# Transformer block: normalised attention with softclamp plus low-rank-adjusted feed-forward, batched

A Trainium2 kernel in raw Bass, and a series of changes to it. Each change is traced through the code, then its result is given.

The kernel walks a pipeline of steps in which one step loads, transposes, projects, attends and finishes different batches at once. Each compute engine runs a fixed slot table (`TENSOR_STEPS`, `SCALAR_STEPS`, `VECTOR_STEPS`, `POOL_STEPS`), and the last number of a three-part task tells how many batches ahead it works. The tensor engine fills three rotating `ps_aux` banks plus `ps_scores`, `ps_o` and `ps_y`, while the vector engine writes normalised head pairs into the single bank `ps_n`. The scalar and vector engines split each pair into a high and a low half in `halves16`, from which the sync engine's transposing DMAs fill `heads_T`. All order between engines comes from counted semaphores, whose targets are mostly computed from batch, pair and slot numbers.

## The inputs

The reference program's inputs, by name, type and shape:

~~~text
L0_attn_tokens: float32 [32, 256, 128]
L0_attn_norm_w: float32 [128]
L0_attn_Wq: float32 [128, 1024]
L0_attn_Wkv: float32 [128, 2048]
L0_attn_Wo: float32 [1024, 128]
L0_attn_q_gamma: float32 [16, 64]
L0_attn_k_gamma: float32 [16, 64]
L0_ffn_W1: float32 [512, 128]
L0_ffn_b1: float32 [512]
L0_ffn_W2: float32 [128, 512]
L0_ffn_b2: float32 [128]
L0_ffn_scale: float32 []
~~~

## The kernel

This version passes the check below. Parts that the changes do not touch are left out, as marked.

~~~python
from contextlib import ExitStack
import concourse.bass as bass
from concourse import mybir
F32 = mybir.dt.float32
F32R = mybir.dt.float32r
BF16 = mybir.dt.bfloat16
F16 = mybir.dt.float16
I32 = mybir.dt.int32
ALU = mybir.AluOpType
ACT = mybir.ActivationFunctionType
AX_X = mybir.AxisListType.X
P = 128
HEADS = 16
DH = 64
PAIRS = HEADS // 2
HIDDEN = 512
HC = HIDDEN // P
RANK = 4
BLOCK = 32
ROWS = 2 * BLOCK + 2 * RANK
SOFTCLAMP = 50.0
LN_EPS = 1e-5
RMS_EPS = 2.0 ** -23
NORM2_MIN = 1e-24
RSQRT_SEED = float(0x5F3759DF - (1 << 22) - (1 << 30))
LIFT = 4.1588830833596715
AUX_BANKS = 3
TENSOR_STEPS = [
    [("scores",), ("values",), ("k", 2, 1), ("k", 3, 1), ("oT", 0, -1)],
    [("scores",), ("values",), ("xT", 0, 2), ("low", 0, 0), ("y", 2), ("oT", 1, -1), ("y", 2)],
    [("scores",), ("values",), ("oT", 2, -1), ("low", 1, 0), ("y", 2), ("oT", 3, -1), ("y", 2)],
    [("scores",), ("values",), ("hid", 0, 0), ("hid", 1, 0), ("y", 3)],
    [("scores",), ("values",), ("q", 0, 2), ("q", 1, 2), ("y", 4)],
    [("scores",), ("values",), ("v", 0, 1), ("v", 1, 1), ("y", 4)],
# ... lines 35 to 37 left out
AUX = [(s, *task) for s, tasks in enumerate(TENSOR_STEPS) for task in tasks if len(task) == 3]
assert len(AUX) % AUX_BANKS == 0
PER_BATCH = {"xT": 1, "q": 4, "k": 4, "v": 4, "oT": 4, "low": 2, "hid": 2}
STAGE = {3: "load", 2: "turn", 1: "front", 0: "attn", -1: "back"}
SCORE_BANKS = 2
RING = 2
VALUES_LAG = 2
SCALAR_STEPS = [
    [("half", 3), ("tanh",), ("q", 3, 1), ("exp",), ("k", 2, 1), ("k", 3, 1)],
    [("half", 3), ("tanh",), ("oT", 0, -1), ("exp",), ("xT", 0, 2)],
    [("half", 3), ("tanh",), ("oT", 1, -1), ("exp",), ("oT", 2, -1)],
    [("half", 3), ("tanh",), ("oT", 3, -1), ("exp",), ("half", 4), ("hid", 0, 0), ("hid", 1, 0)],
    [("tanh",), ("exp",), ("q", 0, 2)],
    [("half", 3), ("tanh",), ("q", 1, 2), ("exp",), ("v", 0, 1), ("v", 1, 1)],
    [("half", 3), ("tanh",), ("exp",), ("k", 0, 2), ("k", 1, 2), ("v", 2, 1)],
    [("half", 3), ("tanh",), ("v", 3, 1), ("exp",), ("q", 2, 2)],
]
VECTOR_STEPS = [
    [("halves", 3), ("q", 2, 1), ("divide",), ("q", 3, 1), ("normalise",), ("result",), ("sum", 4, 1)],
    [("halves", 3), ("divide",), ("normalise",), ("sum", 5, 1), ("sum", 6, 1), ("xT", 0, 2), ("low", 0, 0)],
    [("halves", 3), ("divide",), ("normalise",), ("sum", 7, 1), ("seed", 0), ("seed", 1), ("low", 1, 0)],
    [("halves", 3), ("divide",), ("newton", 0), ("normalise",), ("newton", 1), ("newton", 2), ("newton", 3), ("newton", 4),
     ("halves", 4)],
    [("divide",), ("newton", 5), ("newton", 6), ("newton", 7), ("newton", 8), ("normalise",), ("norm_stats",),
     ("q", 0, 2)],
    [("halves", 3), ("divide",), ("normalise",), ("q", 1, 2), ("sum", 0, 2), ("v", 0, 1)],
    [("halves", 3), ("v", 1, 1), ("divide",), ("normalise",), ("sum", 1, 2), ("v", 2, 1)],
    [("halves", 3), ("divide",), ("normalise",), ("v", 3, 1), ("sum", 2, 2), ("sum", 3, 2)],
]
POOL_STEPS = [
    [("lo",)],
    [("square", 2, 1), ("square", 3, 1), ("lo",)],
    [("bias",), ("lo",)],
    [("select",), ("lo",)],
# ... lines 72 to 76 left out
NORMALISE_LEAD = 4
SELECT_SLOT = 0
STORE_SLOT = 2
class Step:
    def __init__(self, half, odd, stages):
        self.half, self.odd, self.stages = half, odd, stages
        self.number = None if not isinstance(half, int) else 2 * half + odd
    def batch(self, ahead):
        m = self.odd + ahead
        return 2 * self.half + m, m % 2, self.half + m // 2
def stages_of(n, batches):
    out = set()
    if 0 <= n < batches:
# ... lines 90 to 103 left out
def block_kernel(nc, tokens, norm_w, wq, wkv, wo, q_gamma, k_gamma, w1, b1, w2, b2, scale, out):
    batches, seq, dim = tokens.shape
    TT = seq // P
    assert dim == P and TT == 2 and wq.shape[1] == HEADS * DH and w1.shape[0] == HIDDEN and batches % 2 == 0
    QK = 2 * HEADS * DH
    QKV = QK + HEADS * DH
    with ExitStack() as ctx:
        def sb(name, shape, dt=F32):
            return ctx.enter_context(nc.sbuf_tensor(name, shape, dt))
        def sem(name):
            return ctx.enter_context(nc.semaphore(name))
        ps_scores = ctx.enter_context(nc.psum_tensor("ps_scores", [P, SCORE_BANKS, 512], F32))
        ps_o = ctx.enter_context(nc.psum_tensor("ps_o", [P, 512], F32))
        ps_aux = ctx.enter_context(nc.psum_tensor("ps_aux", [P, AUX_BANKS, 512], F32))
        ps_n = ctx.enter_context(nc.psum_tensor("ps_n", [P, 512], F32))
        ps_y = ctx.enter_context(nc.psum_tensor("ps_y", [P, 512], F32))
# ... lines 120 to 204 left out
        norm2_made = sem("norm2_made")
        seed_made = sem("seed_made")
        newton_step = sem("newton_step")
        q_scaled = sem("q_scaled")
        qk_normed = sem("qk_normed")
        scores_done = sem("scores_done")
# ... lines 211 to 215 left out
        o_normed = sem("o_normed")
        aux_filled = {k: sem(f"{k}_filled") for k in PER_BATCH}
        xT_split = sem("xT_split")
        xnT_copied = sem("xnT_copied")
        k_copied = sem("k_copied")
        v_hi_made = sem("v_hi_made")
        v_split = sem("v_split")
        half_hi_made = sem("half_hi_made")
        half_lo_made = sem("half_lo_made")
        heads_turned = [sem(f"heads_turned{c}") for c in range(4)]
        oT_copied = sem("oT_copied")
        sel_copied = sem("sel_copied")
        low_made = sem("low_made")
        weff_made = sem("weff_made")
        gelu_done = sem("gelu_done")
        y_filled = sem("y_filled")
        xb2_made = sem("xb2_made")
        y_added = sem("y_added")
        AUX_READ = {"xT": (xT_split, 1), "q": (q_scaled, 1), "k": (k_copied, 1),
                    "v": (v_split, 1),
                    "oT": (oT_copied, 1), "low": (weff_made, 1), "hid": (gelu_done, 2)}
        def wait(eng, s, value):
            if isinstance(value, int) and value <= 0:
                return
            eng.wait_ge(s, value)
        def wait_bank(eng, st, index):
            for back in range(1, 3 * len(AUX)):
                i = index - back * AUX_BANKS
                rounds, j = i // len(AUX), i % len(AUX)
                if rounds < -1:
                    return
                _, kind, k, ahead = AUX[j]
                if STAGE[ahead] in (st.stages if rounds == 0 else st.before):
                    s, per = AUX_READ[kind]
                    wait(eng, s, per * PER_BATCH[kind] * st.batch(ahead + rounds)[0] + per * (k + 1))
                    return
        def aux_index(kind, k):
            return [(what, n) for _, what, n, _ in AUX].index((kind, k))
        def bank_of(kind, k):
            i = aux_index(kind, k)
            return ps_aux[:, i % AUX_BANKS, :]
        def pair_of(st, slot, lag):
            ahead, pair = (0, slot - lag) if slot >= lag else (-1, slot - lag + PAIRS)
            there = "attn" if ahead == 0 else "back"
            return (ahead, pair) if there in st.stages else None
        def pair_of_qk(par, pair):
            return qk[:, par].rearrange("p t (j n) -> p (t j) n", j=2)[:, :, pair * P:(pair + 1) * P]
        def ahead_of(st, slot, lead):
            ahead, pair = (slot + lead) // PAIRS, (slot + lead) % PAIRS
            return (ahead, pair) if STAGE[ahead] in st.stages else None
        def run_all(eng, run):
            for n in range(-2, batches + 2):
                st = Step(n // 2, n % 2, stages_of(n, batches))
                st.before = stages_of(n - 1, batches)
                run(st)
        block = ctx.enter_context(nc.Block())
        @block.sync
        def _(sp):
            def x_of(b):
                return tokens[bass.ds(b, 1)].rearrange("o (t p) d -> p (o t) d", p=P)
# ... lines 276 to 290 left out
            def load_rows(st):
                b, par, _ = st.batch(1)
                normed, used = [v if isinstance(v, int) else sp.to_reg(v) for v in (b + 1, 3 * b)]
                sp.wait_ge(xn_made, normed)
                if isinstance(b, int) and b == 0:
                    sp.wait_ge(rows_cleared, 1)
                wait(sp, sel_copied, used)
                for j in range(2):
                    for at in range(0, ROWS, BLOCK):
                        sp.dma_start(sel_raw[at:at + 2 * RANK, j], xn[1 + j:4 * RANK + j:2, par, 0])\
                            .then_inc(rows_loaded, 16)
            def turn_heads(st, ahead, pair):
                b, _, _ = st.batch(ahead)
                wait(sp, scores_done, 2 * PAIRS * (b - 1) + 2 * pair + 2)
                for half, made in enumerate((half_hi_made, half_lo_made)):
                    sp.wait_ge(made, PAIRS * b + pair + 1)
                    sp.dma_start(heads_T[:, half, pair].rearrange("p t j n -> p (t j) n"),
                                 halves16[:, pair % 4, half].rearrange("p a n -> p (a n)"),
                                 transpose=True).then_inc(heads_turned[pair % 4], 16)
            def run(st):
# ... lines 311 to 319 left out
                for s in range(PAIRS):
# ... lines 321 to 323 left out
                    if turned:
                        turn_heads(st, *turned)
                    if "store" in st.stages and s == STORE_SLOT:
                        b, par, _ = st.batch(-2)
                        wait(sp, y_added, b + 1)
# ... lines 329 to 331 left out
            for par in range(2):
                sp.wait_ge(y_stored[par], 16 * (batches // 2))
        @block.tensor
        def _(pe):
            def mm3(o, hi_l, lo_l, hi_r, lo_r, last=True):
                pe.matmul(o, hi_l, hi_r, start=True, stop=False)
                pe.matmul(o, hi_l, lo_r, start=False, stop=False)
                return pe.matmul(o, lo_l, hi_r, start=False, stop=last)
            pe.wait_ge(ffn_loaded, 16 * 3)
            pe.wait_ge(ident_made, 2)
            for c in range(HC):
                pe.transpose(ps_scores[:, 0, c * P:(c + 1) * P], w1_raw[:, c], ident[:])
            for c in range(HC):
                pe.transpose(ps_scores[:, 1, c * P:(c + 1) * P], w2_raw[:, c * P:(c + 1) * P], ident[:])
            pe.transpose(ps_o[:, 0:HC], b1_raw[:], ident[0:HC, 0:HC]).then_inc(ffn_turned, 1)
            def aux(st, i, kind, k, ahead):
                wait_bank(pe, st, i)
                bank = ps_aux[:, i % AUX_BANKS, :]
                b, par, _ = st.batch(ahead)
                done = aux_filled[kind]
                if kind == "xT":
                    wait(pe, xn_made, b + 1)
                    for t in range(TT):
                        pe.transpose(bank[:, t * P:(t + 1) * P], xh[:, t], ident[:])
                    for t in range(TT):
                        ins = pe.transpose(bank[:, seq + t * P:seq + (t + 1) * P], xn[:, par, t], ident[:])
                elif kind in ("q", "k"):
                    t, c = k // 2, k % 2 + (0 if kind == "q" else 2)
                    if kind == "q" and k == 0:
                        if isinstance(b, int) and b == 0:
                            pe.wait_ge(w_split, 3)
                        wait(pe, xT_split, b + 1)
                    tok, col = slice(t * P, (t + 1) * P), slice(c * 512, (c + 1) * 512)
                    ins = mm3(bank, xhT_hi[:, par, tok], xhT_lo[:, par, tok], w_hi[:, col], w_lo[:, col])
                elif kind == "v":
                    t, c = k // 2, k % 2
                    tok, col = slice(t * P, (t + 1) * P), slice(QK + c * 512, QK + (c + 1) * 512)
                    ins = mm3(bank, xhT_hi[:, par, tok], xhT_lo[:, par, tok], w_hi[:, col], w_lo[:, col])
                elif kind == "oT":
                    wait(pe, o_normed, PAIRS * b + 2 * k + 2)
                    for j in range(2):
                        for t in range(TT):
                            at = (2 * k + j) * P
                            ins = pe.transpose(bank[:, (j * TT + t) * P:(j * TT + t + 1) * P],
                                               o_sb[:, par, t, at:at + P], ident[:])
                elif kind == "low":
                    wait(pe, low_made, 2 * b + k + 1)
                    rows = low1[:].rearrange("p a b -> p (a b)") if k == 0 else low2[:].rearrange("p a b c -> p (a b c)")
                    ins = pe.matmul(bank, sel_rows[:, 1, :], rows, start=True, stop=True)
                elif kind == "hid":
                    if k == 0:
                        wait(pe, weff_made, 2 * b + 1)
                    for j in range(2):
                        ins = pe.matmul(bank[:, j * seq:(j + 1) * seq], w1_eff[:, 2 * k + j], xnT[:, b % 3],
                                        start=True, stop=True)
                ins.then_inc(done, 1)
            def scores(st, pair):
                b, par, _ = st.batch(0)
# ... lines 390 to 392 left out
                for t in range(TT):
                    for i, (left, right) in enumerate(((hi, hi), (lo, hi), (hi, lo))):
                        for odd in range(2):
                            rows = slice(DH * odd, DH * odd + DH)
                            ins = pe.matmul(ps_scores[:, odd, t * seq:(t + 1) * seq],
                                            heads_T[rows, left, pair, t, k], heads_T[rows, right, pair, :, q],
                                            start=(i == 0), stop=(i == 2))
                            if t == TT - 1 and i == 2:
                                ins.then_inc(scores_done, 1)
            def values(st, s, ahead, pair):
                b, par, _ = st.batch(ahead)
                if pair == 0:
                    wait(pe, v_split, 4 * b + 4)
                wait(pe, lo_made, PAIRS * b + pair + 1)
                wait(pe, o_normed, PAIRS * b + pair)
                n = st.batch(0)[0]
                wait(pe, qk_normed, min(PAIRS * n + s - 1 + NORMALISE_LEAD + 1, PAIRS * batches))
                if s == 3:
                    wait(pe, seed_made, min(2 * (n + 2), 2 * batches))
                if s in (4, 5):
                    wait(pe, newton_step, min(9 * (n + 2) - (4 if s == 4 else 0), 9 * batches))
                buf = pair % RING
                for j in range(2):
                    h = 2 * pair + j
                    hi = probs[:, buf, j].bitcast(BF16)[:, 1::2]
                    for t in range(TT):
                        at = (t * 2 + j) * (DH + 1)
                        full = ps_o[:, at:at + DH + 1]
                        for u in range(TT):
                            col = slice(u * seq + t * P, u * seq + (t + 1) * P)
                            pe.matmul(full, hi[:, col], v_hi[:, par, u, h], start=(u == 0), stop=False)
                            pe.matmul(full[:, 0:DH], hi[:, col], v_lo[:, par, u, h], start=False, stop=False)
                            ins = pe.matmul(full, probs_lo[:, buf, j, col], v_hi[:, par, u, h],
                                            start=False, stop=(u == TT - 1))
                ins.then_inc(attended, 1)
            def result(st, first, count):
                b, par, _ = st.batch(-1)
                n = HC + PAIRS
                for j in range(first, first + count):
                    t, i = j // n, j % n
                    tok, pair = slice(t * P, (t + 1) * P), i - HC
                    o = ps_y[:, tok]
                    if j == 0:
                        wait(pe, gelu_done, 4 * b + 4)
                        wait(pe, y_added, b)
                    if t == 0 and pair >= 0 and pair % 2 == 0:
                        wait(pe, oT_copied, 4 * b + pair // 2 + 1)
                    if pair < 0:
                        ins = pe.matmul(o, hid[:, par, i, tok], w2_eff[:, par, i], start=(i == 0), stop=False)
                    else:
                        ins = pe.matmul(o, oT[:, pair, tok], wo_sb[:, pair], start=False, stop=(i == n - 1))
                if first + count == TT * n:
                    ins.then_inc(y_filled, 1)
            def run(st):
                if st.number == 0:
# ... lines 448 to 466 left out
        def _(act):
            def tanh(st, pair):
                b, _, _ = st.batch(0)
                wait(act, scores_done, 2 * PAIRS * b + 2 * pair + 2)
                wait(act, probs_done, PAIRS * b + pair)
                nc.scalar.activation(clamped[:].rearrange("p j n -> p (j n)"),
                                     ps_scores[:].rearrange("p j n -> p (j n)"), ACT.Tanh).then_inc(clamp_done, 1)
            def exp(st, pair):
                b, _, _ = st.batch(0)
                wait(act, clamp_done, PAIRS * b + pair + 1)
                wait(act, attended, PAIRS * b + pair + 1 - RING)
                nc.scalar.activation(probs[:, pair % RING].rearrange("p j n -> p (j n)"),
                                     clamped[:].rearrange("p j n -> p (j n)"), ACT.Exp, bias=LIFT,
                                     scale=SOFTCLAMP * DH ** -0.5).then_inc(probs_done, 1)
            def half(st, ahead, pair):
                b, _, _ = st.batch(ahead)
                act.wait_ge(qk_normed, PAIRS * b + pair + 1)
                wait(act, heads_turned[pair % 4], 32 * ((PAIRS * b + pair) // 4))
                nc.scalar.copy(halves16[:, pair % 4, 0].rearrange("p a n -> p (a n)"), ps_n[:]).then_inc(half_hi_made, 1)
            def aux(st, kind, k, ahead):
                b, par, _ = st.batch(ahead)
                bank = bank_of(kind, k)
                act.wait_ge(aux_filled[kind], PER_BATCH[kind] * b + k + 1)
                if kind == "xT":
                    nc.scalar.copy(xhT_hi[:, par], bank[:, 0:seq])
                    nc.scalar.copy(xnT[:, b % 3], bank[:, seq:2 * seq]).then_inc(xnT_copied, 1)
                elif kind == "q":
                    wait(act, norm2_made, 8 * (b - 1) + 4 * (k // 2) + k % 2 + 1)
                    nc.scalar.activation(sq_q[:, k], bank, ACT.Square).then_inc(q_squared, 1)
                elif kind == "k":
                    if k == 0:
                        wait(act, qk_normed, PAIRS * (b - 1))
                    t, c = k // 2, 2 + k % 2
                    nc.scalar.copy(qk[:, par, t, c * 512:(c + 1) * 512], bank).then_inc(k_copied, 1)
                elif kind == "v":
                    if k == 0:
                        wait(act, attended, PAIRS * (b - 1))
                    t, c = k // 2, k % 2
                    nc.scalar.copy(v_hi[:, par, t, 8 * c:8 * c + 8, 0:DH],
                                   bank.rearrange("p (h d) -> p h d", d=DH)).then_inc(v_hi_made, 1)
                elif kind == "oT":
                    nc.scalar.copy(oT[:, 2 * k:2 * k + 2], bank.rearrange("p (j t) -> p j t", j=2))\
                        .then_inc(oT_copied, 1)
                elif kind == "hid":
                    for j in range(2):
                        c = 2 * k + j
                        nc.scalar.activation(hid[:, par, c], bank[:, j * seq:(j + 1) * seq], ACT.Gelu,
                                             bias=b1_col[:, c:c + 1]).then_inc(gelu_done, 1)
            def run(st):
                for s in range(PAIRS):
                    for what, *k in SCALAR_STEPS[s]:
                        if what == "tanh":
                            if "attn" in st.stages:
                                tanh(st, s)
                        elif what == "exp":
                            if "attn" in st.stages:
                                exp(st, s)
                        elif what == "half":
                            normed = ahead_of(st, s, *k)
                            if normed:
                                half(st, *normed)
                        elif STAGE[k[1]] in st.stages:
                            aux(st, what, *k)
            for c in range(3):
                part = slice(c * HEADS * DH, (c + 1) * HEADS * DH)
                act.wait_ge(w_scaled, c + 1)
                nc.scalar.copy(w_hi[:, part], w_raw[:, part]).then_inc(w_hi_made, 1)
            act.wait_ge(ffn_turned, 1)
            nc.scalar.copy(b1_col[:], ps_o[:, 0:HC]).then_inc(ffn_copied, 1)
            nc.scalar.copy(w1T[:].rearrange("p a b -> p (a b)"), ps_scores[:, 0]).then_inc(ffn_copied, 1)
            nc.scalar.copy(w2T[:].rearrange("p a b -> p (a b)"), ps_scores[:, 1]).then_inc(ffn_copied, 1)
            act.wait_ge(ffn_copied, 3)
            run_all(act, run)
        @block.vector
        def _(dve):
            v = nc.vector
            v.memset(v_hi[:, :, :, :, DH:DH + 1], 1.0)
            def norm_stats(st, ahead):
                b, par, half = st.batch(ahead)
                dve.wait_ge(x_loaded[par], 16 * (half + 1))
                for t in range(TT):
                    v.bn_stats(stats[:, t], x_in[:, par, t]).then_inc(stats_made, 1)
            def norm_var(st, ahead):
                b, _, _ = st.batch(ahead)
                dve.wait_ge(stats_made, 2 * b + 2)
                wait(dve, xn_made, b)
                v.memset(scratch[:], 0.0)
                for t in range(TT):
                    v.bn_aggr(mean_var[:, t], stats[:, t]).then_inc(meanvar_made, 1)
            def xT_lo(st, bank):
                b, par, _ = st.batch(2)
                dve.wait_ge(xnT_copied, b + 1)
                v.tensor_tensor(xhT_lo[:, par], bank[:, 0:seq], xhT_hi[:, par].bitcast(F32), ALU.subtract).then_inc(xT_split, 1)
            def sum_squares(st, k, ahead):
                b, _, _ = st.batch(ahead)
                t, c = k // 4, k % 4
                if c < 2:
                    squares = sq_q[:, 2 * t + c]
                    dve.wait_ge(q_squared, 4 * b + 2 * t + c + 1)
                else:
                    squares = sq_k[:, c - 2]
                    dve.wait_ge(k_squared, 4 * b + 2 * t + c - 1)
                v.tensor_reduce(norm2[:, 8 * k:8 * k + 8], squares.rearrange("p (h d) -> p h d", d=DH),
                                AX_X, ALU.add).then_inc(norm2_made, 1)
            def seed(st, k):
                b, _, _ = st.batch(1)
                if k == 0:
                    dve.wait_ge(norm2_made, 8 * b + 8)
                    wait(dve, newton_step, 9 * b)
                    v.tensor_scalar(minus_half_norm2, norm2[:], NORM2_MIN, -0.5, ALU.max, ALU.mult)\
                        .then_inc(seed_made, 1)
                else:
                    dve.wait_ge(seed_made, 2 * b + 1)
                    v.tensor_scalar(newton_r[:].bitcast(I32), minus_half_norm2.bitcast(I32), -0.5, RSQRT_SEED,
                                    ALU.mult, ALU.add).then_inc(seed_made, 1)
            def newton(st, k):
                b, _, _ = st.batch(1)
                if k == 0:
                    dve.wait_ge(seed_made, 2 * b + 2)
                wait(dve, newton_step, 9 * b + k)
                if k % 3 == 0:
# ... lines 588 to 590 left out
                else:
                    if k == 8:
                        wait(dve, qk_normed, PAIRS * b)
                    v.scalar_tensor_tensor(rnorm if k == 8 else newton_r[:], newton_a, 1.5, newton_r[:],
                                           ALU.add, ALU.mult).then_inc(newton_step, 1)
            def normalise(st, ahead, pair):
                b, par, _ = st.batch(ahead)
                if pair == 0:
                    dve.wait_ge(newton_step, 9 * b + 9)
                    dve.wait_ge(q_scaled, 4 * b + 4)
                    dve.wait_ge(k_copied, 4 * b + 4)
                wait(dve, half_lo_made, PAIRS * b + pair)
                r = rnorm.rearrange("p (a h) -> p a h", h=HEADS)[:, :, 2 * pair:2 * pair + 2]
                v.tensor_tensor(ps_n[:].rearrange("p (a h d) -> p a h d", h=2, d=DH),
                                pair_of_qk(par, pair).rearrange("p a (h d) -> p a h d", d=DH),
                                r.unsqueeze(3).to_broadcast([P, 2 * TT, 2, DH]), ALU.mult).then_inc(qk_normed, 1)
            def halves(st, ahead, pair):
                b, _, _ = st.batch(ahead)
                dve.wait_ge(half_hi_made, PAIRS * b + pair + 1)
                v.tensor_tensor(halves16[:, pair % 4, 1].rearrange("p a n -> p (a n)"), ps_n[:],
                                halves16[:, pair % 4, 0].rearrange("p a n -> p (a n)"), ALU.subtract)\
                    .then_inc(half_lo_made, 1)
            def divide(st, ahead, pair):
                b, par, _ = st.batch(ahead)
                got = ps_o[:, 0:4 * (DH + 1)].rearrange("p (a d) -> p a d", d=DH + 1)
                dve.wait_ge(attended, PAIRS * b + pair + 1)
                v.reciprocal(rden[:, pair % 2], got[:, :, DH]).then_inc(rden_made, 1)
                dve.wait_ge(rden_made, PAIRS * b + pair + 1)
                if pair == 0:
                    wait(dve, aux_filled["oT"], 4 * (b - 1))
                v.tensor_tensor(o_sb[:, par, :, pair * P:(pair + 1) * P].rearrange("p t (j d) -> p t j d", d=DH),
                                got[:, :, 0:DH].rearrange("p (t j) d -> p t j d", j=2),
                                rden[:, pair % 2].rearrange("p (t j) -> p t j", j=2).unsqueeze(3)
                                .to_broadcast([P, TT, 2, DH]), ALU.mult).then_inc(o_normed, 1)
            def result(st):
                b, par, half = st.batch(-2)
                dve.wait_ge(y_filled, b + 1)
                dve.wait_ge(xb2_made, b + 1)
                wait(dve, y_stored[par], 16 * half)
                v.tensor_tensor(y_sb[:, par].rearrange("p t d -> p (t d)"), ps_y[:, 0:seq],
                                x_b2[:].rearrange("p t d -> p (t d)"), ALU.add).then_inc(y_added, 1)
            def aux(st, kind, k, ahead):
                b, par, _ = st.batch(ahead)
                bank = bank_of(kind, k)
                if kind == "xT":
                    xT_lo(st, bank)
                elif kind == "q":
                    dve.wait_ge(q_squared, 4 * b + k + 1)
                    if k == 0:
                        wait(dve, qk_normed, PAIRS * (b - 1))
                    t, c = k // 2, k % 2
                    v.tensor_tensor(qk[:, par, t, c * 512:(c + 1) * 512], bank, g_bc[:, c * 512:(c + 1) * 512],
                                    ALU.mult).then_inc(q_scaled, 1)
                elif kind == "v":
                    dve.wait_ge(v_hi_made, 4 * b + k + 1)
                    t, c = k // 2, k % 2
                    v.tensor_tensor(v_lo[:, par, t, 8 * c:8 * c + 8], bank.rearrange("p (h d) -> p h d", d=DH),
                                    v_hi[:, par, t, 8 * c:8 * c + 8, 0:DH], ALU.subtract).then_inc(v_split, 1)
                elif kind == "low":
                    dve.wait_ge(aux_filled["low"], 2 * b + k + 1)
                    if k == 1:
                        wait(dve, y_filled, b - 1)
                    o, base = (w1_eff[:], w1T) if k == 0 else (w2_eff[:, par], w2T)
                    v.scalar_tensor_tensor(o, bank.rearrange("p (c n) -> p c n", c=HC), scale_col[:, 0:1], base[:],
                                           ALU.mult, ALU.add)\
                        .then_inc(weff_made, 1)
            def product_of_scales():
                dve.wait_ge(gammas_loaded, 16 * 2)
                v.tensor_scalar(g_raw, g_raw, 1.0, None, ALU.add).then_inc(gammas_made, 1)
                dve.wait_ge(gammas_made, 1)
                v.scalar_tensor_tensor(g_bc[:], g_raw[:, 0], DH / SOFTCLAMP, g_raw[:, 1],
                                       ALU.mult, ALU.mult).then_inc(gammas_made, 1)
            def run(st):
                if st.number == 0:
                    dve.wait_ge(consts_loaded, 16 * 3)
                for s in range(PAIRS):
                    for what, *k in VECTOR_STEPS[s]:
                        if what == "divide":
                            late = pair_of(st, s, VALUES_LAG)
                            if late:
                                divide(st, *late)
                        elif what == "result":
                            if "store" in st.stages:
                                result(st)
                        elif what == "halves":
                            normed = ahead_of(st, s, *k)
                            if normed:
                                halves(st, *normed)
                        elif what == "normalise":
                            now = ahead_of(st, s, NORMALISE_LEAD)
                            if now:
                                normalise(st, *now)
                        elif what == "seed":
                            if "front" in st.stages:
                                seed(st, *k)
                        elif what == "newton":
                            if "front" in st.stages:
                                newton(st, *k)
                        elif what == "norm_stats":
                            if "load" in st.stages:
                                norm_stats(st, 3)
                                norm_var(st, 3)
                        elif STAGE[k[1]] in st.stages:
                            if what == "sum":
                                sum_squares(st, *k)
                            else:
# ... lines 697 to 715 left out
        def _(pool):
            g = nc.gpsimd
            def norm_rstd(st, ahead):
                b, _, _ = st.batch(ahead)
                pool.wait_ge(meanvar_made, 2 * b + 2)
                wait(pool, rstd_made, b)
                g.tensor_scalar(var_eps[:, 0], mean_var[:, :, 1], LN_EPS, None, ALU.add).then_inc(vareps_made, 1)
                g.tensor_scalar(var_eps[:, 1], mean_var[:, :, 1], 1.0 + RMS_EPS, RMS_EPS * LN_EPS,
                                ALU.mult, ALU.add).then_inc(vareps_made, 1)
                pool.wait_ge(vareps_made, 2 * b + 2)
                wait(pool, xn_made, b)
                g.tensor_tensor(rstd[:].rearrange("p a b -> p (a b)"), var_eps[:].rearrange("p a b -> p (a b)"),
                                minus_half[:], ALU.pow).then_inc(rstd_made, 1)
            def norm_apply(st, ahead):
                b, par, _ = st.batch(ahead)
                pool.wait_ge(rstd_made, b + 1)
                wait(pool, aux_filled["xT"], b)
                wait(pool, rows_loaded, 16 * 6 * (b - 1))
                g.tensor_tensor(x_mid[:], x_in[:, par], mean_var[:, :, 0:1].to_broadcast([P, TT, P]), ALU.subtract)\
                    .then_inc(mid_made, 1)
                pool.wait_ge(mid_made, b + 1)
                g.tensor_tensor(xn[:, par], x_mid[:], rstd[:, 0].unsqueeze(2).to_broadcast([P, TT, P]), ALU.mult)
                g.tensor_tensor(xh[:], x_mid[:], rstd[:, 1].unsqueeze(2).to_broadcast([P, TT, P]), ALU.mult)\
                    .then_inc(xn_made, 1)
            def select(st):
                b, _, _ = st.batch(1)
                pool.wait_ge(rows_loaded, 16 * 6 * (b + 1))
                wait(pool, aux_filled["low"], 2 * b)
                g.tensor_copy(sel_rows[:], sel_raw[:]).then_inc(sel_copied, 1)
                pool.wait_ge(sel_copied, 3 * b + 1)
# ... lines 746 to 762 left out
            g.memset(mask2[:], 0.0)
            g.memset(ident[:], 0.0).then_inc(ident_made, 1)
            pool.wait_ge(ident_made, 1)
            g.affine_select(out=ident[:], in_=ident[:], compare_op=ALU.not_equal, fill=1.0, base=0,
# ... lines 767 to 778 left out
            def square(st, k, ahead):
                b, par, _ = st.batch(ahead)
                t, c = k // 2, 2 + k % 2
                part = qk[:, par, t, c * 512:(c + 1) * 512]
                pool.wait_ge(k_copied, 4 * b + k + 1)
                wait(pool, norm2_made, 8 * b + 4 * t + c - 3)
                g.tensor_tensor(sq_k[:, k % 2], part, part, ALU.mult).then_inc(k_squared, 1)
            def lo_part(st, pair):
                b, _, _ = st.batch(0)
                buf = pair % RING
                pool.wait_ge(probs_done, PAIRS * b + pair + 1)
                g.tensor_tensor(probs_lo[:, buf].rearrange("p j n -> p (j n)"), probs[:, buf].rearrange("p j n -> p (j n)"),
                                probs[:, buf].rearrange("p j n -> p (j n)").bitcast(BF16)[:, 1::2],
                                ALU.subtract).then_inc(lo_made, 1)
            def add_bias(st):
                b, par, half = st.batch(-1)
                pool.wait_ge(res_loaded[par], 16 * (half + 1))
                wait(pool, y_added, b)
                g.tensor_tensor(x_b2[:], x_res[:, par], b2_bc[:].unsqueeze(1).to_broadcast([P, TT, P]),
                                ALU.add).then_inc(xb2_made, 1)
# ... lines 799 to 822 left out
_INS = ["L0_attn_tokens", "L0_attn_norm_w", "L0_attn_Wq", "L0_attn_Wkv", "L0_attn_Wo", "L0_attn_q_gamma",
        "L0_attn_k_gamma", "L0_ffn_W1", "L0_ffn_b1", "L0_ffn_W2", "L0_ffn_b2", "L0_ffn_scale"]
def kernel(**inputs):
# ... lines 826 to 831 left out
    for name in _INS:
# ... lines 833 to 836 left out
        args.append(nc.dram_tensor(f"in_{name}_dram", a.shape, _mybir.dt.from_np(a.dtype), kind="ExternalInput").ap())
    shape = tuple(inputs["L0_attn_tokens"].shape)
    out = nc.dram_tensor("out_0_dram", shape, _mybir.dt.float32, kind="ExternalOutput").ap()
# ... lines 840 to 843 left out
~~~

## The check

Each version is built for the chip and then run in the instruction-level simulator with its race detector on. The run must end, and the outputs must be finite and agree with the reference within bounds. A version can fail by a data race (a PSUM bank conflict among them), a semaphore race, a deadlock, NaN or inf, wrong values, a read of memory that it has not written, or a refusal by the build. The simulator fills memory that was never written with NaN and refuses most reads of bytes that still belong to an earlier tile.

## Change 1, to the kernel above

~~~diff
--- before.py
+++ after.py
@@ -487,9 +487,11 @@
                 b, par, _ = st.batch(ahead)
                 bank = bank_of(kind, k)
                 act.wait_ge(aux_filled[kind], PER_BATCH[kind] * b + k + 1)
+                if kind == "v" and k == 0:
+                    act.wait_ge(rstd_made, b + 1)
                 if kind == "xT":
                     nc.scalar.copy(xhT_hi[:, par], bank[:, 0:seq])
-                    nc.scalar.copy(xnT[:, b % 3], bank[:, seq:2 * seq]).then_inc(xnT_copied, 1)
+                    nc.scalar.copy(xnT[:, b % 3], bank[:, 0:seq]).then_inc(xnT_copied, 1)
                 elif kind == "q":
                     wait(act, norm2_made, 8 * (b - 1) + 4 * (k // 2) + k % 2 + 1)
                     nc.scalar.activation(sq_q[:, k], bank, ACT.Square).then_inc(q_squared, 1)
~~~

The scalar engine now waits for `rstd_made` to reach `b + 1` before its first `v` copy, and fills `xnT` from `bank[:, 0:seq]` in place of `bank[:, seq:2 * seq]`. Two things are to be checked: whether `bank[:, 0:seq]` holds the transposed tokens that the `hid` matmuls need in `xnT`, and whether `rstd_made` reaches `b + 1` without depending on scalar work queued behind that wait.

`TT == 2` makes `seq` 256: the `xT` bank takes the transposes of `xh` in columns 0 to 255 and those of `xn` in 256 to 511. `norm_apply` makes both from one `x_mid`, `xn` with `rstd[:, 0]` and `xh` with `rstd[:, 1]`. Their `var_eps` rows are `var` plus 1e-5, and `var` times 1 + 2^-23 plus a term near 1e-12. At variance 1 the results differ by 5 parts in a million, at 0.01 by 5 in ten thousand. So, as long as the tokens' variance is far above 1e-5, `xnT` gets nearly the same normalised tokens in the needed layout, and `xnT_copied` still rides on that copy.

The pool raises `rstd_made` once per batch. `norm_apply` of batch `b` waits for it at `b + 1` before raising `xn_made`, and the tensor `xT` task waits for `xn_made` at `b + 1`. The scalar `("xT", 0, 2)` task of batch `b` waits for that fill in slot 1 of step `b - 2`. `("v", 0, 1)` of batch `b` comes later in the same queue, in slot 5 of step `b - 1`, so the added wait is already met when reached.

Verdict: it passes the check.

Result: the version passed the check.

## Change 2, to the kernel above

~~~diff
--- before.py
+++ after.py
@@ -522,7 +522,7 @@
                             if "attn" in st.stages:
                                 exp(st, s)
                         elif what == "half":
-                            normed = ahead_of(st, s, *k)
+                            normed = ahead_of(st, s, NORMALISE_LEAD - 1)
                             if normed:
                                 half(st, *normed)
                         elif STAGE[k[1]] in st.stages:
~~~

Every `half` entry of `SCALAR_STEPS` now takes its pair from a lead of `NORMALISE_LEAD - 1`, whatever number the entry carries. Two things are to be checked: whether each pair's high half is copied from `ps_n` into `halves16[:, pair % 4, 0]` before `half_hi_made` counts it, and whether every `half` call is ordered against `normalise` writing `ps_n` and `turn_heads` reading `halves16`.

Slot 3 of `SCALAR_STEPS` opens with `("half", 3)`, which is pair 6, and holds `("half", 4)` after `exp`, whose pair was 7. At lead 3 the later entry is pair 6 again. It writes `halves16[:, 2, 0]` a second time and raises `half_hi_made` to 8b + 8, so the count claims a pair 7 copy that was never made.

The repeated call waits for `qk_normed` at 8b + 7 and for `heads_turned[2]` at 32 in batch 0. Pair 6's first copy already met both. Meanwhile `halves` for pair 6 on the vector engine starts once `half_hi_made` reaches 7 and reads `ps_n`; it signals through `half_lo_made`, which `half` does not wait for. The `attended` wait of `exp` reaches back, through `values` at `s == 3`, to the second `seed` in vector slot 2, queued ahead of that `halves`. So a scalar and a vector read of the whole `ps_n` bank stand unordered, a collision under the Trainium skill's "PSUM — Partial Sum Buffer" page.

The call is equally unordered against pair 7's `normalise` writing `ps_n`, but that is queued behind pair 6's `halves`.

Verdict: it fails with a data race.

Result: the version failed with a data race.

~~~text
PsumBankConflict: PSUM bank conflict (core 0): Activation READ(ps_n) and the earlier DVE READ(ps_n) both use PSUM bank 6, partitions 0-31, and nothing orders them: the earlier instruction is DVE instruction #86 and engine Activation is only synchronized with DVE instructions through #84. Two engines may not access one 2048-byte PSUM bank within the same 32-partition quadrant at the same time, reads included and whether or not their bytes overlap (here partitions 0-127 on DVE and 0-127 on Activation): the bank is one single-ported RAM per partition and the hardware does not arbitrate. On trn2 the NEFF runs to completion and NRT reports TRAINIUM_NC_ERROR_TYPE_PSUM_COLLISION (NRT_EXEC_COMPLETED_WITH_ERR, code 1004), a colliding read can return corrupted data and a colliding Activation or DVE write is mostly dropped; measured for every pairing of a PE write, an Activation read or write and a DVE read or write in one block, clean across quadrants and across banks. Order the two with a semaphore wait, or put them on different banks. (neuron-cc's scheduler fences such pairs, in a pass concourse does not run; Tile serializes the accesses to each PSUM bank.)
[cut]
~~~

## Change 3, to the kernel above

~~~diff
--- before.py
+++ after.py
@@ -53,7 +53,7 @@
     [("half", 3), ("tanh",), ("v", 3, 1), ("exp",), ("q", 2, 2)],
 ]
 VECTOR_STEPS = [
-    [("halves", 3), ("q", 2, 1), ("divide",), ("q", 3, 1), ("normalise",), ("result",), ("sum", 4, 1)],
+    [("halves", 3), ("q", 2, 1), ("q", 3, 1), ("divide",), ("normalise",), ("result",), ("sum", 4, 1)],
     [("halves", 3), ("divide",), ("normalise",), ("sum", 5, 1), ("sum", 6, 1), ("xT", 0, 2), ("low", 0, 0)],
     [("halves", 3), ("divide",), ("normalise",), ("sum", 7, 1), ("seed", 0), ("seed", 1), ("low", 1, 0)],
     [("halves", 3), ("divide",), ("newton", 0), ("normalise",), ("newton", 1), ("newton", 2), ("newton", 3), ("newton", 4),
@@ -231,9 +231,9 @@
         y_filled = sem("y_filled")
         xb2_made = sem("xb2_made")
         y_added = sem("y_added")
-        AUX_READ = {"xT": (xT_split, 1), "q": (q_scaled, 1), "k": (k_copied, 1),
-                    "v": (v_split, 1),
-                    "oT": (oT_copied, 1), "low": (weff_made, 1), "hid": (gelu_done, 2)}
+        AUX_READ = {"xT": [(xT_split, 1)], "q": [(q_scaled, 1), (q_squared, 1)], "k": [(k_copied, 1)],
+                    "v": [(v_split, 1)],
+                    "oT": [(oT_copied, 1)], "low": [(weff_made, 1)], "hid": [(gelu_done, 2)]}
         def wait(eng, s, value):
             if isinstance(value, int) and value <= 0:
                 return
@@ -246,8 +246,8 @@
                     return
                 _, kind, k, ahead = AUX[j]
                 if STAGE[ahead] in (st.stages if rounds == 0 else st.before):
-                    s, per = AUX_READ[kind]
-                    wait(eng, s, per * PER_BATCH[kind] * st.batch(ahead + rounds)[0] + per * (k + 1))
+                    for s, per in AUX_READ[kind]:
+                        wait(eng, s, per * PER_BATCH[kind] * st.batch(ahead + rounds)[0] + per * (k + 1))
                     return
         def aux_index(kind, k):
             return [(what, n) for _, what, n, _ in AUX].index((kind, k))
@@ -635,7 +635,7 @@
                 if kind == "xT":
                     xT_lo(st, bank)
                 elif kind == "q":
-                    dve.wait_ge(q_squared, 4 * b + k + 1)
+                    dve.wait_ge(aux_filled["q"], 4 * b + k + 1)
                     if k == 0:
                         wait(dve, qk_normed, PAIRS * (b - 1))
                     t, c = k // 2, k % 2
~~~

The vector `q` task now waits on `aux_filled["q"]` instead of `q_squared`, `wait_bank` waits on both semaphores for `q` banks, and `("q", 3, 1)` moves ahead of `divide`. Two things are to be checked: whether both readers of a `q` bank in `ps_aux` have finished before the tensor engine refills it, and whether the new vector order leaves no cycle of waits among the engines.

A `q` bank has two readers: the scalar `ACT.Square`, which raises `q_squared`, and the vector multiply by `g_bc`, which raises `q_scaled`. `wait_bank` now waits on both counts for kind `q`. The refill therefore follows both reads.

For `k` = 3 the moved task waits on `aux_filled["q"]` alone, since the `qk_normed` wait belongs to `k == 0`. `divide` raises `rden_made` and `o_normed`, neither of which it waits for. The move makes the task wait for nothing that `divide` supplies.

What is left is the two readers against each other. `("q", 0, 2)` is entry 11 of `AUX`, so it fills `ps_aux[:, 2, :]`. In batch 0 the scalar task waits for `aux_filled["q"]` at 1, its `norm2_made` target being negative, and the vector task now waits for the same 1. One increment by the tensor engine releases both, and they read the same 512 columns on 128 partitions with no semaphore between them. By the Trainium skill's "PSUM — Partial Sum Buffer" page, two reads from different engines collide there too.

Verdict: it fails with a data race.

Result: the version failed with a data race.

~~~text
PsumBankConflict: PSUM bank conflict (core 0): Activation READ(ps_aux) and the earlier DVE READ(ps_aux) both use PSUM bank 5, partitions 0-31, and nothing orders them: the earlier instruction is DVE instruction #21 and engine Activation is only synchronized with DVE instructions through #15. Two engines may not access one 2048-byte PSUM bank within the same 32-partition quadrant at the same time, reads included and whether or not their bytes overlap (here partitions 0-127 on DVE and 0-127 on Activation): the bank is one single-ported RAM per partition and the hardware does not arbitrate. On trn2 the NEFF runs to completion and NRT reports TRAINIUM_NC_ERROR_TYPE_PSUM_COLLISION (NRT_EXEC_COMPLETED_WITH_ERR, code 1004), a colliding read can return corrupted data and a colliding Activation or DVE write is mostly dropped; measured for every pairing of a PE write, an Activation read or write and a DVE read or write in one block, clean across quadrants and across banks. Order the two with a semaphore wait, or put them on different banks. (neuron-cc's scheduler fences such pairs, in a pass concourse does not run; Tile serializes the accesses to each PSUM bank.)
[cut]
~~~
